# A change to a kernel

A Trainium2 kernel in raw Bass. Each change is traced through the code before it is run; then its result is given, and at the end why.

## The inputs

From the reference program:

~~~python
kernel_name = 'mk_gnn_resnorm_d2_gnn_r8_6564ee'
_drawn_inputs = setup_inputs
def setup_inputs(seed: int=0):
    np.random.seed(seed)
    _w = jnp.asarray
    def _rec_inputs():
        import jax
        import jax.numpy as jnp
        _gk = jax.random.key(seed)
        x = -0.000202 + 1 * jax.random.normal(jax.random.fold_in(_gk, 1), (12500, 256), jnp.float32)
        src = jax.random.randint(jax.random.fold_in(_gk, 2), (200000,), 0, 12500, jnp.int32)
        dst = jax.random.randint(jax.random.fold_in(_gk, 3), (200000,), 0, 12500, jnp.int32)
        _o = jnp.argsort(dst, stable=True)
        src = src[_o]
        dst = dst[_o]
        return (x, src, dst)
    x, src, dst = _rec_inputs()
    def _L0_gnn_setup():
        import jax, jax.numpy as jnp
        import numpy as np
        N_NODES = 3125
        N_EDGES = 50000
        D = 256
        key = jax.random.key(seed)
        k1, k2, k3, k4, k5 = jax.random.split(key, 5)
        feat = jax.random.normal(k1, (N_NODES, D), dtype=jnp.float32)
        src = jax.random.randint(k2, (N_EDGES,), 0, N_NODES, dtype=jnp.int32)
        dst = jax.random.randint(k3, (N_EDGES,), 0, N_NODES, dtype=jnp.int32)
        a = float(np.sqrt(6.0 / (D + D)))
        W1 = jax.random.uniform(k4, (D, D), minval=-a, maxval=a, dtype=jnp.float32)
        W2 = jax.random.uniform(k5, (D, D), minval=-a, maxval=a, dtype=jnp.float32)
        b = jnp.zeros((D,), dtype=jnp.float32)
        return {'feat': feat, 'W1': W1, 'W2': W2, 'b': b, 'src': src, 'dst': dst}
    _L0_gnn_all = _L0_gnn_setup()
    _L0_gnn_in = {k: v for k, v in _L0_gnn_all.items() if k in ('W1', 'W2', 'b')}
    del _L0_gnn_all
    def _L1_gnn_setup():
        import jax, jax.numpy as jnp
        import numpy as np
        N_NODES = 12500
        N_EDGES = 200000
        IN_DIM = 256
        OUT_DIM = 256
        key = jax.random.key(seed)
        k1, k2, k3 = jax.random.split(key, 3)
        x = jax.random.normal(k1, (N_NODES, IN_DIM), dtype=jnp.float32)
        limit = 0.1 * np.sqrt(6.0 / (IN_DIM + OUT_DIM))
        W = jax.random.uniform(k2, (OUT_DIM, IN_DIM), dtype=jnp.float32, minval=-limit, maxval=limit)
        b = jnp.zeros((OUT_DIM,), dtype=jnp.float32)
        edge_index = jax.random.randint(k3, (2, N_EDGES), 0, N_NODES, dtype=jnp.int64)
        return {'x': x, 'W': W, 'b': b, 'edge_index': edge_index}
    _L1_gnn_all = _L1_gnn_setup()
    _L1_gnn_in = {k: v for k, v in _L1_gnn_all.items() if k in ('W', 'b')}
    del _L1_gnn_all
    return {'x': x, 'src': src, 'dst': dst, 'L0_gnn_W1': _L0_gnn_in['W1'], 'L0_gnn_W2': _L0_gnn_in['W2'], 'L0_gnn_b': _L0_gnn_in['b'], 'L1_gnn_W': _L1_gnn_in['W'], 'L1_gnn_b': _L1_gnn_in['b']}
def setup_inputs(seed=0):
    import zlib
    import numpy as np
    out = dict(_drawn_inputs(seed))
    spreads = {'L0_gnn_b': (0.0, 0.8), 'L1_gnn_b': (0.0, 0.1)}
    factors = {'L0_gnn_W2': 3.893}
    for name, (base, spread) in spreads.items():
        noise = np.random.default_rng([zlib.crc32(name.encode()), seed]).standard_normal(out[name].shape)
        drawn = base * np.exp(spread * noise) if base else spread * noise
        out[name] = jnp.asarray(drawn.astype(out[name].dtype))
    for name, factor in factors.items():
        out[name] = (out[name] * factor).astype(out[name].dtype)
    return out
~~~

## The kernel

This version passes the check below. Parts that the changes do not touch are left out, as marked.

~~~python
import concourse.bass as bass
from concourse import mybir
from contextlib import ExitStack
F32, BF16, I32 = mybir.dt.float32, mybir.dt.bfloat16, mybir.dt.int32
ALU = mybir.AluOpType
ACT = mybir.ActivationFunctionType
AX = mybir.AxisListType
P = 128
D = 256
KF = D // P
NODES = 12500
EDGES = 200000
NW = -(-NODES // P)
NPAD = NW * P
LAST_ROWS = NODES - (NW - 1) * P
ROUNDS = NW // 2
U = 32
TILES = ROUNDS * U
GT = 8
GR = U // GT
GROUPS = TILES // GT
DW = D + 1
PITCH = 264
ACC_W = NW + 1
BLOCKS = -(-TILES // P)
FULL_TILES = EDGES // P
LAST_EDGES = EDGES - FULL_TILES * P
LAST_BLOCK_TILES = TILES - (BLOCKS - 1) * P
PAD_SRC = NPAD - 1
PAD_DST = NODES
HB = 16
PAIR = 2
SB = 4
STEP_BATCHES = 72
STEP_TILES = STEP_BATCHES * SB
SRC_BATCHES = (TILES - STEP_TILES) // HB
SPANS = 8
HI = NW
GPB = P // GT
LAST_K = 1
TURN_U = 20
MIX_U = 24
SPREAD_U = 2
LOOK_U = 14
AHEAD = 3
HOTS = 4
SUMS = 4
QT = U // 4
FINAL = -(-EDGES // P) - (ROUNDS - 1) * U
X_CHUNKS = [(w, min(w + 14, NW)) for w in range(-8, NW, 14)]
X_CHUNKS[0] = (0, X_CHUNKS[0][1])
RAW = U
DUMP = NPAD
SPILL_U = U - 4
SPILL_TILES = 3
SPILL_ROUNDS = ROUNDS - 2
SPILLS = [(i, SPILL_U + n) for i in range(1, 1 + SPILL_ROUNDS) for n in range(SPILL_TILES)]
STAGE = 16
RAW_FIRST = U - STAGE
SPILLS_FIRST = 76
SPILLS_A_CHUNK = 4
EARLY_ROUNDS = 2
EARLY = EARLY_ROUNDS * SPILL_TILES
STAGE_SLOT = [RAW_FIRST + (n - EARLY) % STAGE for n in range(STAGE)]
SPILLS_IN = [sum(STAGE_SLOT[n % STAGE] == u for n in range(len(SPILLS))) for u in range(U)]
def gnn(nc, x, src, dst, w1, w2, b0, wl, b1, out):
    table = [nc.dram_tensor("scaled_x", (NPAD, D), F32, kind="Internal").ap(),
             nc.dram_tensor("x1", (NPAD, D), F32, kind="Internal").ap()]
    spill = nc.dram_tensor("early_rows", (len(SPILLS) * P, D), F32, kind="Internal").ap()
    base_dram = nc.dram_tensor("group_bases", (BLOCKS * GPB,), I32, kind="Internal").ap()
    sums_dram = [nc.dram_tensor(f"sums{n}", (NPAD + P, DW), F32, kind="Internal").ap() for n in range(2)]
    with ExitStack() as ctx:
        def sb(name, shape, dt=F32):
            return ctx.enter_context(nc.sbuf_tensor(name, shape, dt))
        def sem(name):
            return ctx.enter_context(nc.semaphore(name))
        big = sb("big", [P, ACC_W * DW])
        acc = big[:, :].rearrange("p (w f) -> p w f", w=ACC_W)
        x_all = big[:, 0:NW * D].rearrange("p (w f) -> p w f", w=NW)
        ring = sb("ring", [P, U, PITCH])
        ring_flat = ring[:, :, :].rearrange("p u f -> p (u f)")
        nat = [ring_flat[:, n * BLOCKS * P:(n + 1) * BLOCKS * P] for n in range(2)]
        nat_i = [ring_flat[:, (2 + n) * BLOCKS * P:(3 + n) * BLOCKS * P].bitcast(I32) for n in range(2)]
        src_col = sb("src_col", [P, TILES + U], I32)
        dst_col = sb("dst_col", [P, TILES])
        dst_rel = sb("dst_rel", [P, TILES + AHEAD * GT])
        src_lo = sb("src_lo", [P, TILES], BF16)
        src_hi = sb("src_hi", [P, TILES + 2 * U], BF16)
# ... lines 89 to 92 left out
        dst_hot = hot_space
        digit_t = hot_space[:, :, :, :].rearrange("p b t n -> p (b t n)")[:, 0:TILES].bitcast(I32)
        lo_hot = [hot[:, n, :, 0:P, :] for n in range(2)]
        hi_hot = [hot[:, n, :, P:P + HI, :] for n in range(2)]
        steps = dst_rel[:, :].bitcast(BF16)[:, 0:3 * SB * (P + HI)].rearrange("p (n t j) -> p n t j", n=3, t=SB)
        halves = sb("halves", [P, 2, 2, D])
        step_digits = halves[:, :, :, :].rearrange("p s h f -> p (s h f)")[:, 0:2 * STEP_TILES].rearrange(
            "p (d t) -> p d t", d=2)
        idx = sb("idx", [P, U], I32)
        ident = sb("ident", [P, P])
        lower = sb("lower", [P, P])
        between = sb("between", [P, P])
        ones = sb("ones", [P, P])
        zeros = sb("zeros", [P, DW])
        dump_row = sb("dump_row", [P, 1])
        lane = sb("lane", [P, 1])
        epsilon = sb("epsilon", [P, 1])
        bounds = sb("bounds", [P, 2, BLOCKS])
        gmin = sb("gmin", [BLOCKS, GPB])
        gmax = sb("gmax", [BLOCKS, GPB])
        floor_i = sb("floor_i", [BLOCKS, GPB], I32)
        floor_late = sb("floor_late", [BLOCKS, GPB // GR, GR - LAST_K - 1], I32)
        floor_f = sb("floor_f", [BLOCKS, GPB])
        gmin_i = sb("gmin_i", [BLOCKS, GPB], I32)
        bad = sb("bad", [BLOCKS, 4])
        flag = sb("flag", [1, 1], I32)
        base_row = sb("base_row", [1, BLOCKS * GPB], I32)
        block_row = sb("block_row", [1, BLOCKS * GPB], I32)
        base_row_f = sb("base_row_f", [1, BLOCKS * GPB])
        here_mask = sb("here_mask", [P, 2, GROUPS])
        r = sb("r", [P, NW])
        r_edge = sb("r_edge", [P, RAW])
        early_src = r_edge[:, 0:EARLY].bitcast(I32)
        r_spill = sb("r_spill", [P, SPILL_TILES])
        root = sb("root", [P, NW])
        columns = sb("columns", [P, P])
        w1_s = sb("w1_s", [P, KF, D])
        w2_s = sb("w2_s", [P, KF, D])
        wt_s = sb("wt_s", [P, KF, D])
        b0_s = sb("b0_s", [P, D])
        b1_s = sb("b1_s", [P, D])
        x_t = [sb(f"x_t{n}", [P, D]) for n in range(2)]
        a_t = [sb(f"a_t{n}", [P, 2, KF, P]) for n in range(2)]
        out_t = [sb(f"out_t{n}", [P, D]) for n in range(2)]
        sums_t = sb("sums_t", [P, 2, DW])
        kept = sums_t[:, :, :].rearrange("p s f -> p (s f)").bitcast(BF16)
        spill_lo = kept[0:SPILL_ROUNDS, 0:SPILL_TILES * P]
        lo_turned = dst_col[:, 0:SPILL_TILES * P // 2].bitcast(BF16)
        ident_b = kept[:, SPILL_TILES * P:(SPILL_TILES + 1) * P]
        r_parts = kept[:, (SPILL_TILES + 1) * P:(SPILL_TILES + 1) * P + 3 * HI].rearrange("p (n h) -> p n h", n=3)
        spill_idx = [out_t[0][0:SPILL_ROUNDS, :].bitcast(I32), x_t[1][0:SPILL_ROUNDS, 0:P].bitcast(I32)]
        raw_idx = out_t[1][0:U, 0:P].bitcast(I32)
        raw_lo = out_t[1][0:U, P:P + P // 2].bitcast(BF16)
        found = a_t[0][:, :, :, :].rearrange("p h k n -> p (h k n)")[:, 0:4 * HI].rearrange("p (t h) -> p t h", t=4)
        r_rest = a_t[0][:, :, :, :].rearrange("p h k n -> p (h k n)")[:, 0:HI]
        raw_lo_turned = [a_t[1][:, n, :, :].rearrange("p k n -> p (k n)").bitcast(BF16) for n in range(2)]
        wl_s = [a_t[n][:, 0, :, :] for n in range(2)]
        e = [sb(f"e{n}", [P, D]) for n in range(2)]
        spill_found = dst_col[:, 2 * P:2 * P + SPILL_TILES * HI].rearrange("p (t h) -> p t h", t=SPILL_TILES)
        step_rows = [e[n][:, 0:HI] for n in range(2)]
# ... lines 153 to 156 left out
        banks = ctx.enter_context(nc.psum_tensor("banks", [P, 8, 512], F32))
        def group_sum(buf):
            return banks[:, buf, 0:DW]
# ... lines 160 to 177 left out
        bad_summed = sem("bad_summed")
        bases_made = sem("bases_made")
        bases_stored = sem("bases_stored")
        bases_loaded = sem("bases_loaded")
        bases_float = sem("bases_float")
        bases_spread = sem("bases_spread")
# ... lines 184 to 204 left out
        r_taken = sem("r_taken")
        ring_ones = sem("ring_ones")
        x_scaled_act = sem("x_scaled_act")
        x_scaled = sem("x_scaled")
        table_stored = [sem(f"table_stored{c}") for c in range(len(X_CHUNKS))]
        acc_zeroed_act = sem("acc_zeroed_act")
        acc_zeroed = sem("acc_zeroed")
# ... lines 212 to 216 left out
        groups_added = sem("groups_added")
        act_turn = sem("act_turn")
        x_in = [sem(f"x_in{n}") for n in range(2)]
        sums_in = sem("sums_in")
# ... lines 221 to 244 left out
        def group_no(layer, i, k):
            return layer * GROUPS + i * GR + k
        def node_no(layer, m):
            return layer * ROUNDS + m
        def load_x_rows(eng, layer, w, s):
            if layer == 1:
                eng.dma_start(x_t[s][:, :], table[1][bass.ds(w * P, P), :]).then_inc(x_in[s], 16)
            elif isinstance(w, int) and w == NW - 1:
                eng.dma_start(x_t[s][0:LAST_ROWS, :], x[w * P:NODES, :]).then_inc(x_in[s], 16)
            else:
                eng.dma_start(x_t[s][:, :], x[bass.ds(w * P, P), :]).then_inc(x_in[s], 16)
        @block.sync
        def _(sp):
            for n in range(EARLY_ROUNDS):
                first = ((1 + n) * U + SPILL_U) * P
                sp.dma_start(early_src[:, n * SPILL_TILES:(n + 1) * SPILL_TILES],
                             src[first:first + SPILL_TILES * P].rearrange("(u e) -> e u", e=P),
                             allow_slow_non_contiguous=True).then_inc(early_src_loaded, 16)
            for s in range(2):
                sp.sem_inc(stored[s], 16)
            sp.wait_ge(edges_padded, 1)
            for n, edges in enumerate((src, dst)):
                whole = (BLOCKS - 1) * P
                v = nat_i[n].rearrange("p (b e) -> p b e", b=BLOCKS)
                sp.dma_start(v[:, 0:BLOCKS - 1, :],
                             edges[0:whole * P].rearrange("(b p e) -> p b e", p=P, e=P)).then_inc(edges_loaded[n], 16)
                sp.dma_start(v[0:FULL_TILES - whole, BLOCKS - 1, :],
                             edges[whole * P:FULL_TILES * P].rearrange("(p e) -> p e", e=P)).then_inc(edges_loaded[n], 16)
                sp.dma_start(v[FULL_TILES - whole:FULL_TILES - whole + 1, BLOCKS - 1, 0:LAST_EDGES],
                             edges[FULL_TILES * P:EDGES].rearrange("(p e) -> p e", p=1)).then_inc(edges_loaded[n], 16)
            kept_idx = src[U * P:(1 + SPILL_ROUNDS) * U * P].rearrange("(i u e) -> i u e", u=U, e=P)
            sp.dma_start(spill_idx[0], kept_idx[:, SPILL_U:SPILL_U + 2, :]).then_inc(early_idx_loaded, 16)
            sp.dma_start(spill_idx[1], kept_idx[:, SPILL_U + 2, :]).then_inc(early_idx_loaded, 16)
            sp.dma_start(raw_idx, src[0:U * P].rearrange("(u e) -> u e", e=P)).then_inc(early_idx_loaded, 16)
            sp.wait_ge(x_padded, 1)
            x_rows = x[0:(NW - 1) * P, :].rearrange("(w p) f -> p w f", p=P)
            sp.dma_start(x_all[:, 0:NW - 1, :], x_rows).then_inc(x_loaded, 16)
            sp.dma_start(x_all[0:LAST_ROWS, NW - 1, :], x[(NW - 1) * P:NODES, :]).then_inc(x_loaded, 16)
            sp.dma_start(w1_s[:, :, :], w1.rearrange("(k p) n -> p k n", p=P)).then_inc(weights_loaded, 16)
            sp.dma_start(w2_s[:, :, :], w2.rearrange("(k p) n -> p k n", p=P)).then_inc(weights_loaded, 16)
            sp.dma_start(wl_s[0].rearrange("p a b -> p (a b)"), wl[0:P, :]).then_inc(weights_loaded, 16)
            sp.dma_start(wl_s[1].rearrange("p a b -> p (a b)"), wl[P:D, :]).then_inc(weights_loaded, 16)
            sp.dma_start(b0_s[:, :], b0.rearrange("(a n) -> a n", a=1).to_broadcast([P, D])).then_inc(weights_loaded, 16)
            sp.dma_start(b1_s[:, :], b1.rearrange("(a n) -> a n", a=1).to_broadcast([P, D])).then_inc(weights_loaded, 16)
            def store_spill(n):
                sp.wait_ge(rows_in[STAGE_SLOT[n % STAGE]], 16 * (n // STAGE + 1))
                sp.dma_start(spill[n * P:(n + 1) * P, :],
                             ring[:, STAGE_SLOT[n % STAGE], 0:D]).then_inc(spilled[n % STAGE], 16)
            for n in range(SPILLS_FIRST):
                store_spill(n)
            sp.wait_ge(bases_made, 1)
            sp.dma_start(base_dram.rearrange("(b j) -> b j", b=BLOCKS), gmin_i[:, :]).then_inc(bases_stored, 16)
            sp.wait_ge(bases_stored, 16)
            sp.dma_start(base_row[:, :], base_dram.rearrange("(a n) -> a n", a=1)).then_inc(bases_loaded, 16)
            for c, (first, end) in enumerate(X_CHUNKS):
                sp.wait_ge(x_scaled, c + 1)
                sp.dma_start(table[0][first * P:end * P, :].rearrange("(w p) f -> p w f", p=P),
                             x_all[:, first:end, :]).then_inc(table_stored[c], 16)
                for n in range(SPILLS_FIRST + c * SPILLS_A_CHUNK, SPILLS_FIRST + (c + 1) * SPILLS_A_CHUNK):
                    store_spill(n)
            for n in range(SPILLS_FIRST + len(X_CHUNKS) * SPILLS_A_CHUNK, len(SPILLS)):
                store_spill(n)
            sp.wait_ge(lookup_made, 1)
            def load_x(layer, m, w, s):
                load_x_rows(sp, layer, w, s)
            def store(layer, m, w, s):
                sp.wait_ge(out_ready[s], node_no(layer, m) + 1)
                if layer == 0:
                    sp.dma_start(table[1][bass.ds(w * P, P), :], out_t[s][:, :]).then_inc(stored[s], 16)
                elif isinstance(w, int) and w == NW - 1:
                    sp.dma_start(out[w * P:NODES, :], out_t[s][0:LAST_ROWS, :]).then_inc(stored[s], 16)
                else:
                    sp.dma_start(out[bass.ds(w * P, P), :], out_t[s][:, :]).then_inc(stored[s], 16)
            def next_pair(layer, m, loads=False):
                if loads:
                    sp.wait_ge(var_ready, node_no(layer, m) + 1)
                    for s in range(2):
                        load_x(layer, m + 1, 2 * m + 2 + s, s)
                for s in range(2):
                    store(layer, m, 2 * m + s, s)
            def layer_end(layer):
                for s in range(2):
                    sp.wait_ge(stored[s], 16 * ((layer + 1) * ROUNDS + 1))
                if layer == 0:
                    sp.sem_inc(table1_whole, 1)
            def sum_rows(layer, s, w):
                sp.dma_start(sums_t[:, s, :], sums_dram[layer][bass.ds(w * P, P), :]).then_inc(sums_in, 16)
            sp.wait_ge(flag_made, 1)
# ... lines 333 to 365 left out
        def _(g):
# ... lines 367 to 387 left out
            nc.gpsimd.affine_select(out=lower[:, :], in_=lower[:, :], compare_op=ALU.is_gt, fill=0.0, base=0,
                                    pattern=[[-1, P]], channel_multiplier=1).then_inc(consts_made, 1)
            for n, (value, offset) in enumerate(((0.25, 0), (-0.25, 1), (0.25, 1 - P))):
                g.wait_ge(consts_made, 14 + n)
                nc.gpsimd.affine_select(out=between[:, :], in_=between[:, :], compare_op=ALU.not_equal, fill=value,
                                        base=offset, pattern=[[-1, P]], channel_multiplier=1).then_inc(consts_made, 1)
            def gather_quarter(layer, i, q, end=U):
                g.wait_ge(idx_ready, (layer * ROUNDS + i) * 4 + q + 1)
                g.sem_inc(gather_turn, 1)
                for u in range(q * QT, min((q + 1) * QT, end)):
                    if layer == 0 and SPILL_U <= u < SPILL_U + SPILL_TILES:
                        continue
                    g.indirect_dma_start(ring[:, u, 0:D], None, table[layer],
                                         bass.IndirectOffsetOnAxis(ap=idx[:, u:u + 1], axis=0)).then_inc(rows_in[u], 16)
            def gather_raw(u):
                g.indirect_dma_start(ring[:, u, 0:D], None, x,
                                     bass.IndirectOffsetOnAxis(ap=idx[:, u:u + 1], axis=0)).then_inc(rows_in[u], 16)
            def gather_spill(n):
                i, u = SPILLS[n]
                if n >= STAGE:
                    g.wait_ge(spilled[n % STAGE], 16 * (n // STAGE))
                src_idx = early_src[:, n:n + 1] if n < EARLY else src_col[:, i * U + u:i * U + u + 1]
                g.indirect_dma_start(ring[:, STAGE_SLOT[n % STAGE], 0:D], None, x,
                                     bass.IndirectOffsetOnAxis(ap=src_idx, axis=0)
                                     ).then_inc(rows_in[STAGE_SLOT[n % STAGE]], 16)
            g.wait_ge(early_src_loaded, 16 * EARLY_ROUNDS)
            for n in range(EARLY):
                gather_spill(n)
            g.wait_ge(idx_ready, 4)
            g.wait_ge(step_digits_made, 1)
            for n in range(EARLY, len(SPILLS)):
                gather_spill(n)
            for u in range(RAW_FIRST):
                gather_raw(u)
            for u in range(RAW_FIRST, RAW):
                g.wait_ge(spilled[STAGE_SLOT.index(u)], 16 * SPILLS_IN[u])
                gather_raw(u)
            for c in range(len(X_CHUNKS)):
                g.wait_ge(table_stored[c], 16)
            g.wait_ge(flag_made, 1)
            disordered = g.value_load(flag[0:1, 0:1], min_val=0, max_val=1)
# ... lines 429 to 440 left out
            with g.Else():
                g.wait_ge(sums_zeroed, 64)
                for u in range(RAW):
                    g.wait_ge(rows_in[u], 16 * (SPILLS_IN[u] + 1))
                g.sem_inc(tile_over, 1)
                for layer in range(2):
                    if layer == 1:
                        g.wait_ge(table1_whole, 1)
                    with g.Fori(0, TILES) as t:
                        g.wait_ge(one_idx_ready, layer * TILES + t + 1)
                        g.sem_inc(gather_turn, 1)
                        g.indirect_dma_start(ring[:, 0, 0:D], None, table[layer],
                                             bass.IndirectOffsetOnAxis(ap=idx[:, 0:1], axis=0)).then_inc(row_in, 16)
                        g.wait_ge(comb_ready, layer * TILES + t + 1)
                        g.sem_inc(gather_turn, 1)
                        g.indirect_dma_start(sums_dram[layer],
                                             bass.IndirectOffsetOnAxis(ap=idx[:, 1:2], axis=0), ring[:, 1, 0:DW], None,
                                             compute_op=ALU.add).then_inc(row_added, 16)
                        g.wait_ge(row_added, 16 * (layer * TILES + t + 1))
                        g.sem_inc(tile_over, 1)
        @block.scalar
        def _(act):
            for n in range(2):
                act.wait_ge(edges_turned, 1 + n)
                cols = banks[:, 4 * n:4 * n + 4, :].rearrange("p a b -> p (a b)")[:, 0:TILES]
                nc.scalar.copy((src_col[:, 0:TILES], dst_col[:, :])[n], cols).then_inc(edges_in_cols, 1)
            act.wait_ge(consts_made, 17)
            act.drain()
            nc.scalar.copy(src_col[:, TILES:TILES + U], src_col[:, 0:U])
            nc.scalar.copy(idx[:, :], src_col[:, 0:U]).then_inc(idx_ready, 4)
            def step_batch(n, third):
                act.wait_ge(steps_used, n + 1)
                act.sem_inc(act_turn, 1)
                for t in range(SB):
                    for digit, (first, size) in enumerate(((0, P), (P, HI))):
                        last = nc.scalar.activation(steps[:, third, t, first:first + size], columns[:, 0:size], ACT.Sign,
                                                    bias=step_digits[:, digit, bass.ds(n * SB + t, 1)], scale=-1.0)
                last.then_inc(steps_made, 1)
            act.wait_ge(step_digits_made, 1)
            with act.Fori(0, STEP_BATCHES // 3) as b:
                for third in range(3):
                    step_batch(3 * b + third, third)
            act.wait_ge(degree_ready, 1)
            nc.scalar.activation(root[:, :], r[:, :], ACT.Sqrt).then_inc(degree_rooted, 1)
            act.wait_ge(r_made, 1)
            act.wait_ge(x_loaded, 32)
            for first, end in X_CHUNKS:
                for w in range(end - (end - first) * 2 // 5, end):
                    last = nc.scalar.activation(x_all[:, w, :], x_all[:, w, :], ACT.Copy, scale=r[:, w:w + 1])
                last.then_inc(x_scaled_act, 1)
            act.wait_ge(w_turned, 1)
            nc.scalar.copy(wt_s[:, :, :], banks[:, 0, :].rearrange("p (k o) -> p k o", k=KF)).then_inc(w_copied, 1)
            for c, (first, end) in enumerate(X_CHUNKS):
                act.wait_ge(table_stored[c], 16)
                whole = big[:, first * D:end * D].rearrange("p (w f) -> p w f", f=D)
                last = nc.scalar.copy(whole, zeros[:, 0:D].unsqueeze(1).to_broadcast([P, end - first, D]))
            last.then_inc(acc_zeroed_act, 1)
            def refill(layer, i, q):
                act.wait_ge(groups_done, group_no(layer, i, q) + 1)
                act.sem_inc(act_turn, 1)
                nc.scalar.copy(idx[:, q * QT:(q + 1) * QT],
                               src_col[:, bass.ds(i * U + U + q * QT, QT)]).then_inc(idx_ready, 1)
            def clear_sums(m):
                act.wait_ge(mixed, 2 * m + 2)
                act.sem_inc(act_turn, 1)
                nc.scalar.copy(acc[:, bass.ds(2 * m, 2), :],
                               zeros[:, :].unsqueeze(1).to_broadcast([P, 2, DW])).then_inc(acc_zeroed, 1)
            def take_sums(m, sums):
                act.sem_inc(act_turn, 1)
                nc.scalar.copy(halves[:, :, 0, :], sums[:, :, 0:D]).then_inc(sums_taken, 1)
            def take_turned(layer, m):
                parts = 2 if layer == 0 else 1
                for s in range(2):
                    act.wait_ge(halves_turned, 2 * node_no(layer, m) + s + 1)
                    if s == 0:
                        act.wait_ge(projected, 2 * node_no(layer, m) + 2)
                    act.sem_inc(act_turn, 1)
                    nc.scalar.copy(a_t[s][:, 0:parts, :, :].rearrange("p h k n -> p (h k n)"),
                                   turned[s][:, 0:parts * D]).then_inc(a_ready[s], 1)
            def roots(layer, m, loads=False):
                if layer == 0:
                    act.wait_ge(square_ready, m + 1)
                    nc.scalar.activation(pair[2], pair[1], ACT.Sqrt).then_inc(norm_ready, 1)
                act.wait_ge(var_ready, node_no(layer, m) + 1)
                nc.scalar.activation(pair[3], mv[:, :, 1], ACT.Sqrt, bias=epsilon[:, 0:1]).then_inc(var_rooted, 1)
                if loads:
                    for s in range(2):
                        load_x_rows(nc.scalar, layer, 2 * m + 2 + s, s)
            def round_(layer, i, finish):
                for q in range(4):
                    if finish and q == LAST_K + 1:
                        if layer == 0:
                            clear_sums(i - 1)
                        else:
                            act.wait_ge(groups_added, group_no(layer, i, LAST_K + 1) + SUMS)
                            take_sums(i - 1, acc[:, bass.ds(2 * i - 2, 2), :])
                        take_turned(layer, i - 1)
                    refill(layer, i, q)
                    if finish and q == LAST_K + 1:
                        roots(layer, i - 1, loads=True)
            def load_spill(i):
                nc.scalar.dma_start(ring[:, SPILL_U:SPILL_U + SPILL_TILES, 0:D],
                                    spill[bass.ds(i * SPILL_TILES * P, SPILL_TILES * P), :].rearrange(
                                        "(n p) f -> p n f", p=P)).then_inc(spill_back, 16)
            act.wait_ge(flag_made, 1)
            disordered = act.value_load(flag[0:1, 0:1], min_val=0, max_val=1)
            with act.If(disordered == 0):
                for layer in range(2):
                    round_(layer, 0, False)
                    if layer == 0:
# ... lines 551 to 556 left out
                        for i in range(SPILL_ROUNDS, ROUNDS):
                            round_(layer, i, True)
                    else:
                        with act.Fori(1, ROUNDS) as i:
                            round_(layer, i, True)
                    if layer == 0:
                        clear_sums(ROUNDS - 1)
                    else:
                        act.wait_ge(groups_added, 2 * GROUPS + SUMS)
                        take_sums(ROUNDS - 1, acc[:, NW - 2:NW, :])
                    take_turned(layer, ROUNDS - 1)
                    roots(layer, ROUNDS - 1)
            with act.Else():
                for layer in range(2):
                    with act.Fori(0, TILES) as t:
                        act.wait_ge(tile_over, layer * TILES + t + 1)
                        act.sem_inc(act_turn, 1)
                        nc.scalar.copy(idx[:, 0:1], src_col[:, bass.ds(t, 1)]).then_inc(one_idx_ready, 1)
                    with act.Fori(0, ROUNDS) as m:
# ... lines 576 to 581 left out
        def _(v):
            def ordered():
                v.drain()
            def hot_batch(n, batch, half):
                v.wait_ge(hot_used, n + 1)
                for digit, hots, size in ((src_lo, lo_hot, P), (src_hi, hi_hot, HI)):
                    vals = digit[:, bass.ds(batch * HB, HB)].rearrange("p (a c) -> p a c", c=PAIR)
                    shape = [P, HB // PAIR, size, PAIR]
                    last = nc.vector.tensor_tensor(hots[half], vals.unsqueeze(2).to_broadcast(shape),
                                                   count_to[:, 0:size, :].unsqueeze(1).to_broadcast(shape), ALU.is_equal)
                last.then_inc(hot_made, 1)
            v.sem_inc(groups_added, SUMS)
            last_block = (BLOCKS - 1) * P
            nc.vector.memset(nat_i[0][:, last_block:last_block + P], PAD_SRC)
            nc.vector.memset(nat_i[1][:, last_block:last_block + P], PAD_DST).then_inc(edges_padded, 1)
            nc.vector.memset(x_all[:, NW - 1, :], 0.0).then_inc(x_padded, 1)
            for n in range(2):
                v.wait_ge(edges_loaded[n], 48)
                nc.vector.tensor_copy(nat[n], nat_i[n]).then_inc(edges_float, 1)
            ordered()
            by_tile = nat[1].rearrange("p (b e) -> p b e", b=BLOCKS)
            nc.vector.tensor_reduce(bounds[:, 0, :], by_tile, AX.X, ALU.min)
            nc.vector.tensor_reduce(bounds[:, 1, :], by_tile, AX.X, ALU.max).then_inc(bounds_made, 1)
# ... lines 605 to 612 left out
            ordered()
            for n, digit in enumerate((src_lo, src_hi)):
                last = nc.vector.tensor_scalar(step_digits[:, n, :], digit[:, TILES - STEP_TILES:TILES], 0.5, None,
                                               ALU.subtract)
# ... lines 617 to 619 left out
            hot_batch(1, 1, 1)
            with v.Fori(1, SRC_BATCHES // 2) as b:
                for half in range(2):
                    hot_batch(2 * b + half, 2 * b + half, half)
            v.wait_ge(bounds_turned, 1)
            for n, to in enumerate((gmin, gmax)):
                from_tiles = banks[0:BLOCKS, n, 0:P].rearrange("b (j t) -> b j t", t=GT)
                last = nc.vector.tensor_reduce(to[:, :], from_tiles, AX.X, (ALU.min, ALU.max)[n])
            last.then_inc(bounds_read, 1)
            ordered()
            nc.vector.tensor_copy(gmin_i[:, :], gmin[:, :]).then_inc(bases_made, 1)
            v.wait_ge(steps_used, STEP_BATCHES + 3)
            nc.vector.tensor_copy(step_rows[0], step_sums)
            ordered()
            nc.vector.tensor_tensor(step_rows[1][:, 1:HI], step_sums[:, 1:HI], step_rows[0][:, 0:HI - 1], ALU.subtract)
            nc.vector.tensor_tensor(step_rows[1][:, 0:1], step_sums[:, 0:1], step_rows[0][:, HI - 1:HI],
                                    ALU.add).then_inc(step_diffs_made, 1)
            v.wait_ge(counts_whole, 1)
            nc.vector.tensor_scalar(r[:, :], hist, 1.0, None, ALU.max).then_inc(degree_ready, 1)
            v.wait_ge(degree_rooted, 1)
            nc.vector.reciprocal(r[:, :], root[:, :]).then_inc(r_made, 1)
            ordered()
            v.wait_ge(x_loaded, 32)
            for c, (first, end) in enumerate(X_CHUNKS):
                for w in range(first, end - (end - first) * 2 // 5):
                    nc.vector.tensor_scalar(x_all[:, w, :], x_all[:, w, :], r[:, w:w + 1], None, ALU.mult)
                ordered()
                v.wait_ge(x_scaled_act, c + 1)
                v.sem_inc(x_scaled, 1)
            v.wait_ge(w_turned, 1)
            v.wait_ge(early_idx_loaded, 48)
            for n in range(2):
                nc.vector.tensor_scalar(spill_idx[n], spill_idx[n], P - 1, None, ALU.bitwise_and)
            nc.vector.tensor_scalar(raw_idx, raw_idx, P - 1, None, ALU.bitwise_and)
            nc.vector.tensor_copy(ident_b, ident[:, :])
            nc.vector.tensor_copy(r_parts[:, 0, :], r[:, :])
            nc.vector.memset(src_hi[:, TILES:TILES + 2 * U], 0.0)
            ordered()
            nc.vector.tensor_copy(spill_lo[:, 0:2 * P], spill_idx[0])
            nc.vector.tensor_copy(spill_lo[:, 2 * P:3 * P], spill_idx[1])
            nc.vector.tensor_copy(raw_lo, raw_idx)
            nc.vector.tensor_tensor(r_rest, r[:, :], r_parts[:, 0, :], ALU.subtract)
            ordered()
            nc.vector.tensor_copy(r_parts[:, 1, :], r_rest)
            ordered()
            nc.vector.tensor_tensor(r_rest, r_rest, r_parts[:, 1, :], ALU.subtract)
            ordered()
            nc.vector.tensor_copy(r_parts[:, 2, :], r_rest).then_inc(lookup_made, 1)
            ordered()
            nc.vector.tensor_copy(floor_f[:, :], floor_i[:, :])
            ordered()
            nc.vector.tensor_copy(floor_f[:, :].rearrange("b (i k) -> b i k", k=GR)[:, :, LAST_K + 1:],
                                  floor_late[:, :, :])
            ordered()
            nc.vector.tensor_tensor(gmax[:, :], gmax[:, :], gmin[:, :], ALU.subtract)
# ... lines 675 to 683 left out
            nc.vector.tensor_scalar(flag[:, :], banks[0:1, 2, 0:1], 0.0, None, ALU.is_gt).then_inc(flag_made, 1)
            v.wait_ge(bases_loaded, 16)
            nc.vector.tensor_scalar(block_row[:, :], base_row[:, :], P - 1, None, ALU.bitwise_and)
            ordered()
            nc.vector.tensor_copy(base_row_f[:, :], block_row[:, :]).then_inc(bases_float, 1)
            ordered()
            nc.vector.tensor_scalar(block_row[:, :], base_row[:, :], P.bit_length() - 1, None, ALU.arith_shift_right)
            v.wait_ge(edges_in_cols, 2)
            nc.vector.tensor_copy(digit_t, dst_col[:, :])
# ... lines 693 to 699 left out
            v.wait_ge(bases_spread, 1)
            for n, keep in enumerate((ALU.is_le, ALU.is_gt)):
                nc.vector.tensor_scalar(here_mask[:, n, :], banks[:, 7, P:P + GROUPS], lane[:, 0:1], None, keep)
            nc.vector.tensor_copy(lane_row, count_to[:, :, 0])
            ordered()
            def turn_lo(n, turned_lo, cols):
                v.wait_ge(lo_spread, n + 1)
                nc.vector.tensor_scalar(turned_lo, turned[0][:, 0:cols], lane[:, 0:1], None,
                                        ALU.is_equal).then_inc(lo_taken, 1)
            def find_r(n, space, first_tile, count, to):
                shape = [P, count, HI]
                nc.vector.tensor_tensor(space, src_hi[:, bass.ds(first_tile, count)].unsqueeze(2).to_broadcast(shape),
                                        count_to[:, 0:HI, 0].unsqueeze(1).to_broadcast(shape), ALU.is_equal)
                ordered()
                v.wait_ge(r_spread, n + 1)
                nc.vector.tensor_tensor(space, space, turned[1][:, 0:count * HI].rearrange("p (t h) -> p t h", t=count),
                                        ALU.mult)
                ordered()
                nc.vector.tensor_reduce(to, space, AX.X, ALU.add).then_inc(r_taken, 1)
            def group_hot(first_tile, buf, raw=False, early=False):
# ... lines 720 to 723 left out
                if raw:
                    ordered()
                    scale = r_edge[:, first_tile:first_tile + GT].unsqueeze(2).to_broadcast([P, GT, P])
                    last = nc.vector.tensor_tensor(dst_hot[:, buf, :, :], dst_hot[:, buf, :, :], scale, ALU.mult)
                if early:
# ... lines 729 to 733 left out
            for n in range(RAW // 4 + 1):
                if n < RAW // 4:
                    turn_lo(n, raw_lo_turned[n % 2], 4 * P)
                if n > 0:
                    find_r(n - 1, found, 4 * (n - 1), 4, r_edge[:, 4 * (n - 1):4 * n])
                    ordered()
            nc.vector.memset(big[:, NW * D:ACC_W * DW], 0.0)
            for g in range(AHEAD):
                group_hot(g * GT, g, raw=True)
            def load_block(i, k):
                return v.value_load(block_row[0:1, bass.ds(i * GR + k, 1)], min_val=0, max_val=NW - 1)
            def add_group(layer, i, k, block):
                v.wait_ge(groups_done, group_no(layer, i, k) + 1)
                for n in range(2):
                    here = big[:, bass.ds((block + n) * DW, DW)]
                    last = nc.vector.scalar_tensor_tensor(here, group_sum(k), here_mask[:, n, bass.ds(i * GR + k, 1)],
                                                          here, ALU.mult, ALU.add)
                last.then_inc(groups_added, 1)
            def mix(m, sums):
                two = bass.ds(2 * m, 2)
                nc.vector.scalar_tensor_tensor(pair[0], sums[:, :, D], 0.0, r[:, two], ALU.is_gt, ALU.mult)
                for s in range(2):
                    v.wait_ge(x_in[s], 16 * (m + 1))
                    nc.vector.scalar_tensor_tensor(halves[:, s, 0, :], x_t[s][:, :], root[:, bass.ds(2 * m + s, 1)],
                                                   sums[:, s, 0:D], ALU.mult, ALU.add)
                    nc.vector.tensor_tensor(halves[:, s, 1, :], x_t[s][:, :], sums[:, s, 0:D],
                                            ALU.mult).then_inc(mixed, 1)
                ordered()
            def finish_sums(layer, m, sums):
                for s in range(2):
                    v.wait_ge(stored[s], 16 * (node_no(layer, m) + 1))
                if layer == 0:
# ... lines 766 to 777 left out
                    ordered()
                    v.sem_inc(square_ready, 1)
                else:
                    nc.vector.tensor_scalar(pair[0], sums[:, :, D], 1.0, None, ALU.add)
                    ordered()
# ... lines 783 to 796 left out
            def moments(layer, m):
# ... lines 798 to 812 left out
                ordered()
                v.sem_inc(var_ready, 1)
            def norm(layer, m):
                v.wait_ge(var_rooted, node_no(layer, m) + 1)
                nc.vector.reciprocal(pair[3], pair[3])
                ordered()
                for s in range(2):
                    nc.vector.tensor_scalar(out_t[s][:, :], out_t[s][:, :], mv[:, s, 0:1], scal[:, 6 + s:7 + s],
                                            ALU.subtract, ALU.mult).then_inc(out_ready[s], 1)
                ordered()
# ... lines 823 to 864 left out
            with v.Else():
                v.wait_ge(acc_zeroed_act, 1)
                ordered()
                v.sem_inc(acc_zeroed, 1)
                for layer in range(2):
                    with v.Fori(0, TILES) as t:
# ... lines 871 to 890 left out
                        ordered()
                        v.sem_inc(comb_ready, 1)
                    with v.Fori(0, ROUNDS) as m:
                        v.wait_ge(sums_in, 32 * (node_no(layer, m) + 1))
# ... lines 895 to 900 left out
        def _(pe):
            pe.sem_inc(hot_used, 2)
            pe.sem_inc(steps_used, 3)
            pe.sem_inc(projected, 2)
            pe.wait_ge(consts_made, 17)
            def turn_edges(n):
                pe.wait_ge(edges_float, n + 1)
                for b in range(BLOCKS):
                    rows = P if b < BLOCKS - 1 else LAST_BLOCK_TILES
                    last = nc.tensor.transpose(banks[:, 4 * n + b // 4, (b % 4) * P:(b % 4) * P + rows],
                                               nat[n][0:rows, b * P:(b + 1) * P], ident[0:rows, 0:rows])
                last.then_inc(edges_turned, 1)
            def hist_batch(n, half, first, last_one):
                pe.wait_ge(hot_made, n + 1)
                for t in range(HB):
                    last = nc.tensor.matmul(hist, lo_hot[half][:, t // PAIR, :, t % PAIR],
                                            hi_hot[half][:, t // PAIR, :, t % PAIR],
                                            start=first and t == 0, stop=last_one and t == HB - 1)
                last.then_inc(hot_used, 1)
            def step_batch(n, third, first, last_one):
                pe.wait_ge(steps_made, n + 1)
                for t in range(SB):
                    last = nc.tensor.matmul(step_sums, steps[:, third, t, 0:P], steps[:, third, t, P:P + HI],
                                            start=first and t == 0, stop=last_one and t == SB - 1)
                last.then_inc(steps_used, 1)
            turn_edges(0)
# ... lines 927 to 929 left out
            for n in range(2):
                last = nc.tensor.transpose(banks[0:BLOCKS, n, 0:P], bounds[:, n, :], ident[:, :])
            last.then_inc(bounds_turned, 1)
            pe.wait_ge(edges_in_cols, 2)
            def span(n, first, last_one):
                per_span, steps_per_span = SRC_BATCHES // SPANS, STEP_BATCHES // SPANS
                for k in range(per_span):
                    hist_batch(n * per_span + k, k % 2, first and k == 0, False)
                    if k < steps_per_span:
                        step_batch(n * steps_per_span + k, k % 3, first and k == 0,
                                   last_one and k == steps_per_span - 1)
            span(0, True, False)
# ... lines 942 to 947 left out
            pe.wait_ge(weights_loaded, 96)
            for o, half in enumerate(wl_s):
                for k in range(KF):
                    last = nc.tensor.transpose(banks[:, 0, k * D + o * P:k * D + (o + 1) * P], half[:, k, :], ident[:, :])
            last.then_inc(w_turned, 1)
            pe.wait_ge(bad_counted, 1)
            nc.tensor.matmul(banks[0:1, 2, 0:1], bad[:, 0:1], ones[0:BLOCKS, 0:1],
                             start=True, stop=True).then_inc(bad_summed, 1)
            pe.wait_ge(bases_float, 1)
            nc.tensor.matmul(banks[:, 7, P:P + GROUPS], ones[0:1, :], base_row_f[:, 0:GROUPS],
                             start=True, stop=True).then_inc(bases_spread, 1)
            def spread_lo(pick, rows, cols, place):
                return nc.tensor.matmul(turned[0][:, place:place + cols], pick, rows, start=True, stop=True)
            def look_up(n, turned_lo, count):
                pe.wait_ge(lo_taken, n + 1)
                for t in range(count):
                    for part in range(3):
                        last = nc.tensor.matmul(turned[1][:, t * HI:(t + 1) * HI], turned_lo[:, t * P:(t + 1) * P],
                                                r_parts[:, part, :], start=part == 0, stop=part == 2)
                last.then_inc(r_spread, 1)
# ... lines 968 to 979 left out
            def turn_halves(layer, m):
                for s in range(2):
                    if layer == 0:
                        pe.wait_ge(mixed, 2 * m + s + 1)
                    elif s == 0:
                        pe.wait_ge(sums_taken, m + 1)
                    for h in range(2 if layer == 0 else 1):
                        for k in range(KF):
                            place = (h * KF + k) * P
                            last = nc.tensor.transpose(turned[s][:, place:place + P], halves[:, s, h, k * P:(k + 1) * P],
                                                       ident[:, :])
                    last.then_inc(halves_turned, 1)
            def products(layer, m):
                weights = (w1_s, w2_s) if layer == 0 else (wt_s,)
                for s in range(2):
                    pe.wait_ge(a_ready[s], node_no(layer, m) + 1)
                    parts = [(a_t[s][:, h, k, :], w[:, k, :]) for h, w in enumerate(weights) for k in range(KF)]
                    for n, (left, right) in enumerate(parts):
                        last = nc.tensor.matmul(project[s], left, right, start=n == 0, stop=n == len(parts) - 1)
                    last.then_inc(projected, 1)
            def round_(layer, i, finish, end=U, mix_u=MIX_U):
                for k in range(GR):
                    pe.wait_ge(dst_hot_made, group_no(layer, i, k) + 1)
                    pe.wait_ge(groups_added, group_no(layer, i, k) + 1)
                    tiles = range(k * GT, min((k + 1) * GT, end))
                    for u in tiles:
                        if SPILL_U <= u < SPILL_U + SPILL_TILES and layer == 0 and finish:
                            pe.wait_ge(spill_back, 16 * i)
                        elif SPILL_U <= u < SPILL_U + SPILL_TILES:
                            pe.wait_ge(rows_in[u], 16 * (SPILLS_IN[u] + layer + i + 1))
                        else:
                            rounds_before = layer * (ROUNDS if u < FINAL else ROUNDS - 1) + i
                            pe.wait_ge(rows_in[u], 16 * (SPILLS_IN[u] + rounds_before + 1))
# ... lines 1013 to 1052 left out
def same(ring):
    return ring[:, 2, 0:P]
_INS = ["x", "src", "dst", "L0_gnn_W1", "L0_gnn_W2", "L0_gnn_b", "L1_gnn_W", "L1_gnn_b"]
def kernel(**inputs):
# ... lines 1057 to 1062 left out
    for name in _INS:
        a = np.ascontiguousarray(inputs[name])
        arrays[f"in_{name}"] = a
        args.append(nc.dram_tensor(f"in_{name}", a.shape, mb.dt.from_np(a.dtype), kind="ExternalInput").ap())
    result = nc.dram_tensor("result", (NODES, D), mb.dt.float32, kind="ExternalOutput").ap()
# ... lines 1068 to 1071 left out
~~~

## The check

Each version is built for the chip and then run in the instruction-level simulator with its race detector on. The run must end, and the outputs must be finite and agree with the reference within bounds. A version can fail by a data race, a semaphore race, a deadlock, NaN or inf, wrong values, a read of memory that it has not written, or a refusal by the build. The simulator fills memory that was never written with NaN and refuses most reads of bytes that still belong to an earlier tile.

## Change 1, to the kernel above

~~~diff
--- before.py
+++ after.py
@@ -57,8 +57,6 @@
 SPILLS = [(i, SPILL_U + n) for i in range(1, 1 + SPILL_ROUNDS) for n in range(SPILL_TILES)]
 STAGE = 16
 RAW_FIRST = U - STAGE
-SPILLS_FIRST = 76
-SPILLS_A_CHUNK = 4
 EARLY_ROUNDS = 2
 EARLY = EARLY_ROUNDS * SPILL_TILES
 STAGE_SLOT = [RAW_FIRST + (n - EARLY) % STAGE for n in range(STAGE)]
@@ -122,7 +120,7 @@
         here_mask = sb("here_mask", [P, 2, GROUPS])
         r = sb("r", [P, NW])
         r_edge = sb("r_edge", [P, RAW])
-        early_src = r_edge[:, 0:EARLY].bitcast(I32)
+        early_src = sb("early_src", [P, EARLY], I32)
         r_spill = sb("r_spill", [P, SPILL_TILES])
         root = sb("root", [P, NW])
         columns = sb("columns", [P, P])
@@ -290,19 +288,7 @@
                 sp.wait_ge(rows_in[STAGE_SLOT[n % STAGE]], 16 * (n // STAGE + 1))
                 sp.dma_start(spill[n * P:(n + 1) * P, :],
                              ring[:, STAGE_SLOT[n % STAGE], 0:D]).then_inc(spilled[n % STAGE], 16)
-            for n in range(SPILLS_FIRST):
-                store_spill(n)
-            sp.wait_ge(bases_made, 1)
-            sp.dma_start(base_dram.rearrange("(b j) -> b j", b=BLOCKS), gmin_i[:, :]).then_inc(bases_stored, 16)
-            sp.wait_ge(bases_stored, 16)
-            sp.dma_start(base_row[:, :], base_dram.rearrange("(a n) -> a n", a=1)).then_inc(bases_loaded, 16)
-            for c, (first, end) in enumerate(X_CHUNKS):
-                sp.wait_ge(x_scaled, c + 1)
-                sp.dma_start(table[0][first * P:end * P, :].rearrange("(w p) f -> p w f", p=P),
-                             x_all[:, first:end, :]).then_inc(table_stored[c], 16)
-                for n in range(SPILLS_FIRST + c * SPILLS_A_CHUNK, SPILLS_FIRST + (c + 1) * SPILLS_A_CHUNK):
-                    store_spill(n)
-            for n in range(SPILLS_FIRST + len(X_CHUNKS) * SPILLS_A_CHUNK, len(SPILLS)):
+            for n in range(len(SPILLS)):
                 store_spill(n)
             sp.wait_ge(lookup_made, 1)
             def load_x(layer, m, w, s):
@@ -482,12 +468,26 @@
                     step_batch(3 * b + third, third)
             act.wait_ge(degree_ready, 1)
             nc.scalar.activation(root[:, :], r[:, :], ACT.Sqrt).then_inc(degree_rooted, 1)
+            act.wait_ge(bases_made, 1)
+            nc.scalar.dma_start(base_dram.rearrange("(b j) -> b j", b=BLOCKS), gmin_i[:, :]).then_inc(bases_stored, 16)
+            def store_table(c, first, end):
+                act.wait_ge(x_scaled, c + 1)
+                act.sem_inc(act_turn, 1)
+                act.wait_ge(x_scaled_act, c + 1)
+                nc.scalar.dma_start(table[0][first * P:end * P, :].rearrange("(w p) f -> p w f", p=P),
+                                    x_all[:, first:end, :]).then_inc(table_stored[c], 16)
             act.wait_ge(r_made, 1)
             act.wait_ge(x_loaded, 32)
-            for first, end in X_CHUNKS:
+            for c, (first, end) in enumerate(X_CHUNKS):
                 for w in range(end - (end - first) * 2 // 5, end):
                     last = nc.scalar.activation(x_all[:, w, :], x_all[:, w, :], ACT.Copy, scale=r[:, w:w + 1])
                 last.then_inc(x_scaled_act, 1)
+                if c == 0:
+                    act.wait_ge(bases_stored, 16)
+                    nc.scalar.dma_start(base_row[:, :], base_dram.rearrange("(a n) -> a n", a=1)).then_inc(bases_loaded, 16)
+                else:
+                    store_table(c - 1, *X_CHUNKS[c - 1])
+            store_table(len(X_CHUNKS) - 1, *X_CHUNKS[-1])
             act.wait_ge(w_turned, 1)
             nc.scalar.copy(wt_s[:, :, :], banks[:, 0, :].rearrange("p (k o) -> p k o", k=KF)).then_inc(w_copied, 1)
             for c, (first, end) in enumerate(X_CHUNKS):
@@ -644,7 +644,6 @@
                 for w in range(first, end - (end - first) * 2 // 5):
                     nc.vector.tensor_scalar(x_all[:, w, :], x_all[:, w, :], r[:, w:w + 1], None, ALU.mult)
                 ordered()
-                v.wait_ge(x_scaled_act, c + 1)
                 v.sem_inc(x_scaled, 1)
             v.wait_ge(w_turned, 1)
             v.wait_ge(early_idx_loaded, 48)
~~~

### Trace

1. Hunks in order.
 - Constants: `SPILLS_FIRST` and `SPILLS_A_CHUNK` go.
 - `early_src`: was a bitcast view of `r_edge`, now its own `[P, EARLY]` I32 buffer, 6 columns, 24 bytes a partition.
 - Sync queue: the 76 + 8·4 + rest split of spill stores becomes one loop. The store of `gmin_i`, the load of `base_row` and the eight table stores leave, with waits on `bases_made`, `bases_stored` and `x_scaled`.
 - Scalar queue: gains those transfers, a helper `store_table`, waits on `x_scaled` and `x_scaled_act`, and increments of `act_turn`.
 - Vector queue: loses `v.wait_ge(x_scaled_act, c + 1)` in the scaling loop.

2. Do the removed constants have other readers? In the printed lines they appear only in the removed sync loops. `SPILLS_IN` is built from `STAGE_SLOT` and `SPILLS`, both kept. Closed.

3. Who writes the new `early_src` before it is read? `sp.dma_start(early_src[:, n * SPILL_TILES:(n + 1) * SPILL_TILES], ...)` runs for n = 0 and 1: columns 0-2 and 3-5, both into `early_src_loaded`. The reader waits `16 * EARLY_ROUNDS` = 32, the full total of both. `gather_spill` takes column n for n < 6. All six columns are written under that name, in the right dtype. `r_edge` is now written only by `find_r`, on columns 4(n-1) to 4n for eight blocks, all 32. It loses a sharer and gains none.

4. Does SBUF still hold it? Bytes per partition, printed buffers: `big` 99·257·4 = 101772; `ring` 33792; `src_col` 6400; `dst_col` 6272; `dst_rel` 6368; `src_lo` 3136; `src_hi` 3264. That is 161004. `halves` 4096, `idx` 128, four 512-byte squares 2048, `zeros` 1028: 168304. Three scalars and `bounds` 116, five 64-byte group tiles 320, `floor_late` 32, `bad` 16, `flag` 4: 168792. Three base rows 2496, `here_mask` 1568, `r` and `root` 784, `r_edge` 128, `r_spill` 12, `columns` 512: 174292. Weights 6144, biases 2048, `x_t` 2048, `a_t` 4096, `out_t` 2048, `sums_t` 2056, `e` 2048: 194780. `hot_space` is declared in omitted lines; if it holds 4·8·128 floats it is 16384, giving 211164, plus a few more omitted tiles. The Trainium skill's SBUF page puts about 208 KiB, 212992 bytes, at the kernel's disposal. The total cannot be formed exactly. The change adds 24 bytes, so a refusal would need the old total to sit within one small tile of the limit. That is unproved and stays a residual risk.

5. Sync queue order. Can the plain spill loop block for ever? There are 47·3 = 141 spills. Store n waits `rows_in[STAGE_SLOT[n % STAGE]]` at 16·(n//16 + 1): store 0 wants slot 26 at 16, store 16 wants slot 26 at 32, store 140 (140 % 16 = 12, slot 22) wants 144. The gather of n ≥ 16 waits `spilled[n % STAGE]` at 16·(n//16): gather 16 needs store 0, gather 140 needs store 124. Gathers otherwise wait `early_src_loaded`, `idx_ready` and `step_digits_made`, none of which depends on the moved transfers. The dependency runs strictly backwards in n; no cycle. The weight and x loads precede the loop as before.

6. First moved transfer. `act.wait_ge(bases_made, 1)` guards the store of `gmin_i`. Vector makes it with `tensor_copy(gmin_i...)`, placed before `degree_ready`, which scalar has already awaited; no stall. Its increment goes to `bases_stored`, whose only wait of 16 moved to the scalar queue with it. The load into `base_row` follows `act.wait_ge(bases_stored, 16)`. The skill's DMA page says that sharing a queue does not order a dependent DMA and that the full completion increment does; that wait is present. `base_row` is read by vector after `v.wait_ge(bases_loaded, 16)`. Shapes are unchanged, 13·16 each way.

7. Scaling loop by hand. `X_CHUNKS` is (0,6), (6,20), ..., (76,90), (90,98): eight chunks.
 - c = 0: scalar scales w 4-5, increments `x_scaled_act`, then loads the base row.
 - c = 1: scales w 15-19, then `store_table(0, 0, 6)` waits `x_scaled` ≥ 1 and `x_scaled_act` ≥ 1.
 - c = 4: scales w 57-61, then stores chunk 3, rows 34-47, with waits of 4.
 - c = 7: scales w 95-97, stores chunk 6; after the loop chunk 7 is stored with waits of 8.
 Vector scales w 0-3 of chunk 0 and w 90-94 of chunk 7, so the halves meet without overlap.

8. Does the store read an unfinished half? Vector's half: its `ordered()` drain precedes `v.sem_inc(x_scaled, 1)`. Scalar's half: the last activation carries `x_scaled_act`, and `act.wait_ge(x_scaled_act, c + 1)` stands just before the DMA. Scalar's queue is strict FIFO per the skill, and the increment is attached to the engine instruction, so it signals completion. When chunk 0 is stored the count may be 1 or 2, but both increments come from one engine in order, so the wait has one meaning. Closed by that wait.

9. Does removing vector's wait create a cycle or a hole? Vector now runs through all eight chunks without scalar, having passed `r_made` and `x_loaded`; scalar waits on vector only. The wait also ordered vector's later writes behind scalar's scaling, which touched `r` (read) and `x_all`. Vector's printed writes afterwards go to, among others, `spill_idx`, `raw_idx`, `sums_t` views, the tail of `src_hi`, `a_t` views, floors and flags, `base_row_f`, `hot_space`, and `big[:, NW * D:ACC_W * DW]`, columns 25088 up. `x_all` ends at 25088. `r` is not rewritten after the reciprocal. Scalar's older work on `steps`, `columns` and `root` precedes `degree_rooted`, which vector still awaits. The accumulator's zeroing remains under `acc_zeroed_act`; the fallback branch prints that wait, and the fast branch's entry is in omitted lines.

10. Is `x_all` cleared too soon? Scalar zeroing chunk c follows `act.wait_ge(table_stored[c], 16)`, one semaphore per chunk, and covers the same columns `first * D:end * D`. Gathers of `table[0]` come after the GPSIMD waits on all eight `table_stored`.

11. Later scalar waits. `w_turned` needs `weights_loaded` at 96, six loads issued on sync before the spills; PE does not need the table stores for it. Vector needs `bases_loaded` after `flag_made`, already requested at c = 0. No loop. `act_turn` has no printed waiter and is already bumped in loops. Scalar-issued DMAs are used elsewhere, so the engine is legal.

12. Omitted parts of `finish_sums`, `group_hot`, `kernel`, `moments` and `round_` are not decisive for the moved code. No failure follows. The riskiest new access is the scalar-issued read of `x_all[:, first:end, :]`, closed by the pair of waits on `x_scaled` and `x_scaled_act`. The residual doubt is the 24 bytes in a nearly full SBUF and the lost transitive order against omitted lines. The forecast is a pass.

Verdict before the run: it passes the check (chance of passing: 86 in 100).

### Result

The version passed the check. It also gave the right result on a Trainium2 chip.

## Why change 1 passed

A near version failed with a data race:

~~~text
RaceCondition: Single-core race (core 0)
WRITE(r_edge) without proper synchronization with prior op READ(r_edge) that updates rows_in26 to 16, but this WRITE only waited on rows_in26 >= 0.
Prior Instruction I-643 :  PL DMACopy out=[dt.float32@ring_set+6864:[[8448, 128], [1, 256]]] in=[dt.float32@in_x_set:[[256, 12500], [1, 256]], dt.int32@r_edge_set:[[32, 128], [1, 1]], R[Pool_last_index_641]] queue=qPoolDynamic mode=Copy oob_is_err=True cce_op=AluOpType.bypass single_packet=False ant_dge_precooked=False  update:S[rows_in26]+=16
[cut]
~~~

From that version to this one:

~~~diff
--- before.py
+++ after.py
@@ -121,5 +121,5 @@
         r = sb("r", [P, NW])
         r_edge = sb("r_edge", [P, RAW])
-        early_src = r_edge[:, 0:EARLY].bitcast(I32)
+        early_src = sb("early_src", [P, EARLY], I32)
         r_spill = sb("r_spill", [P, SPILL_TILES])
         root = sb("root", [P, NW])
~~~

The easiest place to break was the buffer holding the first six gather indices. In the near version `early_src` was `r_edge[:, 0:EARLY].bitcast(I32)`, and vector's `find_r` later writes `r_edge`. The message names the pair: a Pool gather reading `r_edge` that raises `rows_in26` to 16, and a write of `r_edge` that "only waited on rows_in26 >= 0". Slot 26 is `STAGE_SLOT[0]`, so the reader is spill 0.

In the kernel before the change the shared view was safe by a chain. Sync ran `store_spill(n)` for 76 spills, each waiting on its `rows_in`, before it issued the load into `base_row`. Vector then held at `v.wait_ge(bases_loaded, 16)`, which precedes `find_r`. Change 1 moves that load to the scalar queue, which has no printed wait on `rows_in` before it, so `bases_loaded` no longer shows that the early gathers are over.

The line that keeps this version right is `early_src = sb("early_src", [P, EARLY], I32)`: `r_edge` no longer carries the indices. The rule, from the message, is that a compute write must wait for an earlier DMA's read of the same bytes to complete.

The moved table store is guarded by its own waits on `x_scaled` and `x_scaled_act`.

The trace in hindsight. The forecast was right. Step 3 decided it, noting that `r_edge` "loses a sharer", but it did not say why that was needed: the `rows_in` to `bases_loaded` chain through the sync queue was gone. Steps 5 and 6 followed the two ends of that chain without joining them.

Step 9 is false in "scalar waits on vector only": the scaling loop also has `act.wait_ge(bases_stored, 16)`, raised by a DMA. Its list after "Vector's printed writes afterwards go to" omits `r_edge`, written by `find_r`, the very buffer of the near race.

The other counts hold: 141 spills, eight chunks, slots 26 and 22, and the 211164-byte sum, in which the size of `hot_space` is a guess. The result settles the doubts left in step 12 as far as this run goes: the 24 bytes fit, and the omitted lines that ran showed no fault.

To carry over. When a transfer moves to another engine's queue, list the waits that stood before it on the old queue, and check every reused buffer whose write was ordered only through that transfer's semaphore.
